# A change to a kernel

A Trainium2 kernel in Tile for eight cores. Each change is traced through the code before it is run; then its result is given, and at the end why.

## The inputs

From the reference program:

~~~python
kernel_name = 'mk_conv_preact_d1_conv_nchw256_336103'
~~~

The reference program's inputs, by name, type and shape, before any split over the cores:

~~~text
x: bfloat16 [32, 256, 56, 56]
L0_conv_qk_w: bfloat16 [512, 256]
L0_conv_v_w: bfloat16 [256, 256]
~~~

## The kernel

This version passes the check below.

~~~python
import concourse.bass as bass
from concourse import mybir
from concourse.libnrt import PhysicalAddress, get_dma_mask_from_physical
from concourse.masks import make_identity
from concourse.replica_groups import logical_to_physical_core_id
BF = mybir.dt.bfloat16
F32 = mybir.dt.float32
AF = mybir.ActivationFunctionType
OP = mybir.AluOpType
POOL = mybir.EngineType.Pool
NIMG = 4
HW = 3136
SLOTS = 3
PIECES = 32
EPS = 1e-5
SCALE = 64 ** (-0.5)
CENTER = 2.0 ** -32
SAFE = 62
ROOM = 2560.0 ** 2
def input_shard_spec():
    return {}
class Main:
    def __init__(self, tc, ins, outs):
        self.tc, self.nc = tc, tc.nc
        self.x, self.wqk, self.wv = ins["x"], ins["L0_conv_qk_w"], ins["L0_conv_v_w"]
        self.out = outs[0]
    def pools(self, es):
        tc = self.tc
        e = es.enter_context
        self.cst = e(tc.sbuf_pool(name="cst", bufs=1))
        self.xp = e(tc.sbuf_pool(name="xp", bufs=2))
        self.xt_p = e(tc.sbuf_pool(name="xt_p", bufs=3))
        self.up = e(tc.sbuf_pool(name="up", bufs=2))
        self.vp = e(tc.sbuf_pool(name="vp", bufs=3))
        self.np_ = e(tc.sbuf_pool(name="natp", bufs=5))
        self.pp = e(tc.sbuf_pool(name="pp", bufs=8))
        self.sp = e(tc.sbuf_pool(name="sp", bufs=2))
        self.one = e(tc.sbuf_pool(name="one", bufs=1))
        self.ps = e(tc.psum_pool(name="ps", bufs=1))
        self.turn = 0
    def consts(self):
        nc, cst, keep = self.nc, self.cst, self.keep
        self.ident = keep.tile([128, 128], BF, name="ident")
        make_identity(nc, self.ident[:])
        self.G = keep.tile([128, 128], F32, name="G")
        nc.vector.memset(self.G[:], 0.125)
        g3 = self.G[:].rearrange("p (g e) -> p g e", e=8)
        nc.gpsimd.affine_select(
            out=g3, in_=g3, compare_op=OP.is_ge, fill=0.0, base=0,
            pattern=[[-8, 16], [0, 8]], channel_multiplier=1,
        )
        nc.gpsimd.affine_select(
            out=g3, in_=g3, compare_op=OP.is_ge, fill=0.0, base=7,
            pattern=[[8, 16], [0, 8]], channel_multiplier=-1,
        )
        self.nhalf = keep.tile([128, 2], F32, name="nhalf")
        nc.vector.memset(self.nhalf[:], -0.5)
        self.worst = cst.tile([128, 196], BF, name="worst")
        nc.gpsimd.memset(self.worst[:], 1.0)
        self.sums = cst.tile([128, 16], F32, name="sums")
        self.group = 0
        self.ones = keep.tile([128, 128], BF, name="ones")
        nc.gpsimd.memset(self.ones[:], 1.0)
        self.flags = keep.tile([128, 7, 2], F32, name="flags")
        nc.vector.memset(self.flags[:], 1.0)
        self.sel = cst.tile([128, 4, 64], BF, name="sel")
        nc.vector.memset(self.sel[:], 0.0)
        nc.vector.memset(self.sel[0:49, 0, 8:64], 1.0)
        for i in range(8):
            o = 64 * (i % 2)
            nc.vector.memset(self.sel[o:o + 49, i // 2, i:i + 1], 1.0)
        self.B = cst.tile([128, 8, 64], BF, name="B")
        nc.vector.tensor_tensor(
            out=self.B[:],
            in0=self.ident[:, 0:8].unsqueeze(2).to_broadcast([128, 8, 64]),
            in1=self.ident[:, 64:72].unsqueeze(2).to_broadcast([128, 8, 64]),
            op=OP.add,
        )
        nc.vector.tensor_scalar(out=self.B[:], in0=self.B[:], scalar1=CENTER, scalar2=None, op0=OP.mult)
        self.v_buf = [[cst.tile([128, 4, 8, 2, 64], BF, name=f"v{x}{i}") for x in "rc"] for i in range(2)]
        for z in self.v_buf:
            for y in z:
                nc.gpsimd.memset(y[:].rearrange("p b j c m -> p (b j c) m")[:, :, 49:64], 0.0)
    def weights(self, exact=False):
        nc = self.nc
        xn = self.xp.tile([128, 2, HW], BF, name="xn")
        raw = xn[:, 0, 0:1536].rearrange("p (b c) -> p b c", b=6)
        nc.sync.dma_start(out=raw[:, 0:4, :], in_=self.wqk.rearrange("(b p) c -> p b c", p=128))
        nc.sync.dma_start(out=raw[:, 4:6, :], in_=self.wv.rearrange("(b p) c -> p b c", p=128))
        if not exact:
            self.WT = self.keep.tile([128, 2, 768], BF, name="WT")
            self.fits = self.keep.tile([128, 1], F32, name="fits")
            en = self.sp.tile([128, 2], BF, name="en")
            junk = xn[:, 1, 0:512]
            for i in range(2):
                nc.scalar.activation(
                    junk.rearrange("p (b c) -> p b c", b=2), raw[:, 2 * i:2 * i + 2, :], AF.Square,
                    accum_out=en[:, i:i + 1],
                )
            ps = self.psum("psE")[:, 0:2]
            nc.tensor.matmul(ps, self.ones[:], en[:], start=True, stop=True)
            tot = self.sp.tile([128, 2], F32, name="tot")
            nc.vector.tensor_copy(tot[:], ps)
            nc.vector.tensor_scalar(
                out=self.fits[:], in0=tot[:, 0:1], scalar1=tot[:, 1:2], scalar2=ROOM, op0=OP.mult, op1=OP.is_le
            )
        for ct in range(2):
            for b in range(6):
                ps = self.psum("psW", BF)
                nc.tensor.transpose(ps[:, 0:128], raw[:, b, ct * 128:(ct + 1) * 128], self.ident[:])
                dst = self.WT[:, ct, b * 128:(b + 1) * 128]
                if b < 2 and not exact:
                    nc.scalar.activation(dst, ps[:, 0:128], AF.Copy, scale=self.fits[:])
                else:
                    nc.scalar.copy(dst, ps[:, 0:128])
    def psum(self, name, dt=F32):
        self.turn += 1
        return self.ps.tile([128, 512 if dt == F32 else 1024], dt, name=name, tag=f"u{self.turn % 8}")
    def load(self, n):
        nc = self.nc
        xt = self.xt_p.tile([128, 2, HW], BF, name="xt")
        src = self.x[bass.ds(self.pid * NIMG + n, 1)].rearrange("o (t p) h w -> p (o t) (h w)", p=128)
        for ct in range(2):
            nc.sync.dma_start(out=xt[:, ct, :], in_=src[:, ct, :])
        return xt
    def norm_steps(self, xt, img, split=False):
        nc, sp = self.nc, self.sp
        bn = self.one.tile([128, 2, 7, 6], F32, name="bn")
        mv = sp.tile([128, 2, 2], F32, name="mv")
        def stat(ct, a):
            nc.vector.bn_stats(bn[:, ct, a, :], xt[:, ct, a * 448:(a + 1) * 448])
        def finish():
            nbn = 1 if split else 2
            for ct in range(nbn):
                nc.vector.bn_aggr(mv[:, ct, :], bn[:, ct].rearrange("p a s -> p (a s)"))
            sq = sp.tile([128, 2, 1], F32, name="sq")
            nc.vector.tensor_tensor(out=sq[:, 0:nbn], in0=mv[:, 0:nbn, 0:1], in1=mv[:, 0:nbn, 0:1], op=OP.mult)
            nc.vector.tensor_tensor(out=mv[:, 0:nbn, 1:2], in0=mv[:, 0:nbn, 1:2], in1=sq[:, 0:nbn], op=OP.add)
            if split:
                nc.vector.tensor_scalar(out=mv[:, 1, :], in0=sums[:], scalar1=1.0 / HW, scalar2=None, op0=OP.mult)
        def group():
            gp = self.psum("psG")[:, 0:512]
            nc.tensor.matmul(gp[:, 0:4], self.G[:], mv[:].rearrange("p a s -> p (a s)"), start=True, stop=True)
            gm = sp.tile([128, 2, 2], F32, name="gm")
            nc.vector.tensor_copy(gm[:].rearrange("p a s -> p (a s)"), gp[:, 0:4])
            var = sp.tile([128, 2, 1], F32, name="var")
            nc.vector.tensor_tensor(out=var[:], in0=gm[:, :, 0:1], in1=gm[:, :, 0:1], op=OP.mult)
            nc.vector.scalar_tensor_tensor(
                out=var[:], in0=gm[:, :, 1:2], scalar=EPS, in1=var[:], op0=OP.add, op1=OP.subtract
            )
            rs = sp.tile([128, 2, 1], F32, name="rs")
            nc.gpsimd.tensor_tensor(out=rs[:], in0=var[:], in1=self.nhalf[:].unsqueeze(2), op=OP.pow)
            nb = sp.tile([128, 2, 1], F32, name="nb")
            nc.vector.scalar_tensor_tensor(
                out=nb[:], in0=gm[:, :, 0:1], scalar=-1.0, in1=rs[:], op0=OP.mult, op1=OP.mult
            )
            img["xn"] = self.xp.tile([128, 2, HW], BF, name="xn")
            img["coef"] = rs, nb
        def scale(ct, sl=slice(0, HW)):
            rs, nb = img["coef"]
            nc.vector.tensor_scalar(
                out=img["xn"][:, ct, sl], in0=xt[:, ct, sl], scalar1=rs[:, ct, :], scalar2=nb[:, ct, :],
                op0=OP.mult, op1=OP.add,
            )
        if split:
            sums = sp.tile([128, 2], F32, name="sums")
            junk = self.xp.tile([128, 2, HW], BF, name="xn")
            nc.scalar.activation(junk[:, 1, :], xt[:, 1, :], AF.Square, accum_out=sums[:, 1:2])
            def total():
                nc.vector.tensor_scalar(
                    out=junk[:, 0, :], in0=xt[:, 1, :], scalar1=1.0, scalar2=0.0, op0=OP.mult, op1=OP.add,
                    accum_out=sums[:, 0:1],
                )
            def pieces():
                for sl in (slice(0, 896), slice(896, HW)):
                    for ct in range(2):
                        scale(ct, sl)
            return [lambda a=a: stat(0, a) for a in range(7)] + [total, finish, group, pieces]
        return [lambda ct=ct, a=a: stat(ct, a) for ct in range(2) for a in range(7)] + [
            finish, group, lambda: scale(0), lambda: scale(1)
        ]
    def proj_steps(self, u, img, order):
        nc, up = self.nc, self.up
        t = u["t"]
        first = u["n"] == 0 and t == 0
        vs = self.v_buf[(u["n"] * 2 + t) % 2]
        u["vr"], u["vc"] = vs
        def k_parts(a, s):
            z5 = u["kr"][:, 0:HW].rearrange("p (i j a b) -> p a i j b", i=8, j=8, a=7)[:, a]
            far = [(z5, s.rearrange("p (i b j) -> p i j b", i=8, b=7))]
            z5 = u["kc"][:, 0:HW].rearrange("p (i j a b) -> p i a j b", i=8, j=8, a=7)
            s4 = s.rearrange("p (r j b) -> p r j b", r=8, j=8)
            return far, [(z5[:, a, a:7], s4[:, 0:7 - a]), (z5[:, a + 1, 0:a + 1], s4[:, 7 - a:8])]
        def v_parts(a, s):
            s5 = s.rearrange("p (i c b j) -> p i c j b", i=4, c=2, b=7)
            far = [
                (vs[0][:, :, :, c, 7 * a:7 * a + 7].rearrange("p i j b -> p i j b"), s5[:, :, c]) for c in range(2)
            ]
            z = vs[1][:, :, :, :, 0:49].rearrange("p i j c (a b) -> p i c a j b", a=7)
            s4 = s.rearrange("p (r j b) -> p r j b", r=8, j=8)
            return far, [
                (z[:, a // 2, a % 2, a:7], s4[:, 0:7 - a]),
                (z[:, (a + 1) // 2, (a + 1) % 2, 0:a + 1], s4[:, 7 - a:8]),
            ]
        def step(which, a):
            if a == 0 and which == "k":
                for nm in ("kr", "kc"):
                    u[nm] = up.tile([128, HW + 16], BF, name=nm)
                    nc.gpsimd.memset(u[nm][:, HW:HW + 16], 0.0)
            elif a == 0 and which == "q":
                u["q"] = up.tile([128, HW], BF, name="q")
            ob = {"q": t, "k": 2 + t, "v": 4 + t}[which]
            ps = self.psum("psP")[:, 0:448]
            for ct in range(2):
                nc.tensor.matmul(
                    ps, self.WT[:, ct, ob * 128:(ob + 1) * 128],
                    img["xn"][:, ct, a * 448:(a + 1) * 448], start=(ct == 0), stop=(ct == 1),
                )
            if which == "q":
                nc.scalar.activation(u["q"][:, a * 448:(a + 1) * 448], ps, AF.Copy)
                return
            parts = k_parts if which == "k" else v_parts
            if first or (which == "k" and a in (3, 6)):
                far, near = parts(a, ps)
                for d, s in far + near:
                    if which == "v":
                        nc.scalar.activation(d, s, AF.Relu)
                    elif first:
                        nc.vector.tensor_copy(d, s)
                    else:
                        nc.scalar.activation(d, s, AF.Copy)
                return
            nat = self.np_.tile([128, 448], BF, name="nat")
            nc.scalar.activation(nat[:], ps, AF.Relu if which == "v" else AF.Copy)
            far, near = parts(a, nat[:])
            for d, s in far + near:
                nc.gpsimd.tensor_copy(d, s)
        return [lambda w=w, p=p: step(w, p) for w, p in order]
    def windows(self, u, kind, r, j):
        o = (r * 8 + j) * 49
        if kind == 0:
            q = u["q"][:].rearrange("p (a i b j) -> p i j a b", a=7, i=8, b=7)[:, r, j]
        else:
            q = u["q"][:].rearrange("p (i a j b) -> p i j a b", i=8, a=7, j=8)[:, r, j]
        return q, u["kr" if kind == 0 else "kc"][:, o:o + 64]
    def vt_step(self, u, kind, b):
        nc = self.nc
        u["vt", kind, b] = vt = [self.vp.tile([128, 8, 64], BF, name=f"vt{h}") for h in range(2)]
        v = u["vr" if kind == 0 else "vc"][:, b].rearrange("p j c m -> p j (c m)")
        ps = [self.psum("psV", BF) for _ in range(2)]
        for j in range(8):
            for h in range(2):
                i = slice(64 * h, 64 * h + 64)
                nc.tensor.transpose(ps[h][:, j * 64:(j + 1) * 64], v[i, j], self.ident[i, i])
        nc.vector.tensor_copy(vt[0][:].rearrange("p j d -> p (j d)"), ps[0][:, 0:512])
        nc.scalar.activation(vt[1][:].rearrange("p j d -> p (j d)"), ps[1][:, 0:512], AF.Copy)
    def s_step(self, u, kind, b):
        nc = self.nc
        S = [self.psum("psS") for _ in range(2)]
        for j in range(8):
            for h in range(2):
                for c in range(2):
                    q, k = self.windows(u, kind, 2 * b + c, j)
                    nc.tensor.matmul(
                        S[h][64 * c:64 * c + 64, j * 49:(j + 1) * 49], k[64 * h:64 * h + 64],
                        q[64 * h:64 * h + 64], start=True, stop=True, skip_group_check=True,
                    )
        u["P", kind, b] = P = [self.pp.tile([128, 392], BF, name=f"P{h}") for h in range(2)]
        for h in range(2):
            nc.scalar.activation(P[h][:], S[h][:, 0:392], AF.Exp, scale=SCALE)
    def den_step(self, u, kind):
        nc = self.nc
        D = self.psum("psD")
        for b in range(4):
            for h in range(2):
                nc.tensor.matmul(
                    D[64 * h:64 * h + 64, 0:392], self.sel[:, b, :], u["P", kind, b][h][:],
                    start=(b == 0), stop=(b == 3),
                )
        u["rec", kind] = rec = self.sp.tile([128, 392], BF, name="rec")
        def invert():
            ln = self.one.tile([128, 392], F32, name="ln")
            nc.scalar.activation(ln[:], D[:, 0:392], AF.Ln, scale=CENTER)
            nc.scalar.activation(
                rec[:], ln[:], AF.Exp, scale=-1.0, accum_out=self.sums[:, self.group:self.group + 1]
            )
            self.group += 1
            for z in (rec[:, 0:196], rec[:, 196:392]):
                w = self.worst[:].bitcast(mybir.dt.int16)
                nc.gpsimd.tensor_tensor(out=w, in0=w, in1=z.bitcast(mybir.dt.int16), op=OP.min)
        return invert
    def rb_step(self, u, kind, b):
        nc = self.nc
        rec, P = u["rec", kind], u["P", kind, b]
        rb = [self.psum("psR") for _ in range(2)]
        for h in range(2):
            i = slice(64 * h, 64 * h + 64)
            nc.tensor.matmul(
                rb[h][:, 0:392], self.B[i, 2 * b:2 * b + 2, :].rearrange("p c m -> p (c m)"), rec[i, :],
                start=True, stop=True,
            )
        for h in range(2):
            nc.vector.tensor_tensor(out=P[h][:], in0=P[h][:], in1=rb[h][:, 0:392], op=OP.mult)
    def av_step(self, u, kind, b):
        nc = self.nc
        P, vt = u["P", kind, b], u["vt", kind, b]
        o = [self.psum("psA") for _ in range(2)]
        for j in range(8):
            for c in range(2):
                for h in range(2):
                    oc = o[c][64 * h:64 * h + 64, 0:392]
                    if kind == 0:
                        oc = oc.rearrange("p (a b j) -> p j a b", a=7, b=7)[:, j]
                    else:
                        oc = oc.rearrange("p (a j b) -> p j a b", a=7, j=8)[:, j]
                    nc.tensor.matmul(
                        oc, vt[h][64 * c:64 * c + 49, j, :], P[h][64 * c:64 * c + 49, j * 49:(j + 1) * 49],
                        start=True, stop=True, skip_group_check=True,
                    )
        first = kind == u["kinds"][0]
        dst = u["to"][:]
        src = u["xt"][:, u["t"], :] if first else dst
        for c in range(2):
            r = 2 * b + c
            if kind == 0:
                v = "p (a i w) -> p i a w"
                d, s = (z.rearrange(v, a=7, i=8)[:, r] for z in (dst, src))
                o3 = o[c][:, 0:392].rearrange("p (a w) -> p a w", a=7)
            else:
                d, s = (z[:, 392 * r:392 * r + 392] for z in (dst, src))
                o3 = o[c][:, 0:392]
            nc.vector.tensor_tensor(out=d, in0=o3, in1=s, op=OP.add)
    def exchange(self, u=None, b=None):
        nc, tc, cc = self.nc, self.tc, self.cc
        came, free = cc.sems[0:SLOTS], cc.sems[SLOTS:2 * SLOTS]
        p = self.pieces
        take = len(self.sent) > self.taken
        give = max(self.given, SLOTS) <= (p + 1 if u else p) < PIECES
        for arm in tc.SwitchCoreId([POOL], n=128):
            r = arm.logical % 8
            l0 = arm.logical - r
            phys = [logical_to_physical_core_id(l0 + s) for s in range(8)]
            if r == 0:
                if p == 0:
                    cc.wait_entry_barrier(synchronizes=[z[:] for z in self.land] + [self.flags[:]])
                if take:
                    i = self.taken % SLOTS
                    masks = [get_dma_mask_from_physical(phys[s], phys[0]) for s in range(1, 8)]
                    cc.wait_inc(came[i], sum(bin(m).count("1") for m in masks), acquire=[self.land[i][:]])
                if give:
                    i = (p + 1 if u else p) % SLOTS
                    cc.remote_sem_update_broadcast(free[i], release=[self.land[i][:]])
                    cc.wait_inc(free[i], 2, acquire=[self.own[:]])
            elif u:
                if p >= SLOTS:
                    cc.wait_inc(free[p % SLOTS], 2, block_collective=True)
                pa = PhysicalAddress.from_phys(phys[0])
                cc.remote_dma(
                    self.land[p % SLOTS][:, r - 1, :], u["to"][:, 784 * b:784 * b + 784],
                    remote_sem=came[p % SLOTS], pid=pa.pnc, routing_id=pa.rid,
                    dma_engine_mask=get_dma_mask_from_physical(phys[r], phys[0]),
                )
        if take:
            self.store(self.taken, *self.sent[self.taken])
            self.taken += 1
        if give:
            self.given = (p + 1 if u else p) + 1
        if u:
            self.sent.append((u, b))
            self.pieces += 1
    def store(self, p, u, b):
        nc, tc = self.nc, self.tc
        n, t = u["n"], u["t"]
        sl = slice(784 * b, 784 * b + 784)
        with tc.If(self.pid == 0):
            o = self.out.rearrange("(s n) c h w -> c s n (h w)", n=NIMG)[t * 128:(t + 1) * 128, :, n, sl]
            nc.sync.dma_start(out=o[:, 0], in_=u["to"][:, sl])
            nc.sync.dma_start(out=o[:, 1:8], in_=self.land[p % SLOTS][:])
    def verdict(self):
        nc, tc, cc = self.nc, self.tc, self.cc
        sem = cc.sems[2 * SLOTS]
        ok = self.sp.tile([128, 16], F32, name="ok")
        nc.vector.tensor_scalar(out=ok[:], in0=self.sums[:], scalar1=2.0 ** SAFE, scalar2=None, op0=OP.is_le)
        low = self.sp.tile([128, 1], F32, name="low")
        nc.vector.tensor_reduce(out=low[:], in_=self.worst[:], axis=mybir.AxisListType.X, op=OP.min)
        self.mine = self.keep.tile([128, 2], F32, name="mine")
        nc.vector.tensor_reduce(out=self.mine[:, 0:1], in_=ok[:], axis=mybir.AxisListType.X, op=OP.min)
        nc.vector.tensor_scalar(
            out=self.mine[:, 1:2], in0=low[:], scalar1=2.0 ** -SAFE, scalar2=self.fits[:], op0=OP.is_ge, op1=OP.mult
        )
        for arm in tc.SwitchCoreId([POOL], n=128):
            r = arm.logical % 8
            l0 = arm.logical - r
            phys = [logical_to_physical_core_id(l0 + s) for s in range(8)]
            if r == 0:
                masks = [get_dma_mask_from_physical(phys[s], phys[0]) for s in range(1, 8)]
                cc.wait_inc(sem, sum(bin(m).count("1") for m in masks), acquire=[self.flags[:]])
            else:
                pa = PhysicalAddress.from_phys(phys[0])
                cc.remote_dma(
                    self.flags[:, r - 1, :], self.mine[:], remote_sem=sem, pid=pa.pnc, routing_id=pa.rid,
                    dma_engine_mask=get_dma_mask_from_physical(phys[r], phys[0]),
                )
    def judge(self):
        nc, keep = self.nc, self.keep
        low = keep.tile([128, 2], F32, name="low")
        nc.vector.tensor_reduce(
            out=low[:, 0:1], in_=self.flags[:].rearrange("p r s -> p (r s)"), axis=mybir.AxisListType.X, op=OP.min
        )
        nc.vector.tensor_reduce(out=low[:, 1:2], in_=self.mine[:], axis=mybir.AxisListType.X, op=OP.min)
        good = keep.tile([128, 1], BF, name="good")
        nc.vector.tensor_tensor(out=good[:], in0=low[:, 0:1], in1=low[:, 1:2], op=OP.mult)
        ps = self.psum("psF")
        nc.tensor.matmul(ps[0:1, 0:1], good[:], self.ones[:, 0:1], start=True, stop=True)
        self.bad = keep.tile([1, 1], mybir.dt.int32, name="bad")
        nc.vector.tensor_scalar(
            out=self.bad[:], in0=ps[0:1, 0:1], scalar1=-1.0, scalar2=128.0, op0=OP.mult, op1=OP.add
        )
    def exact(self):
        nc, tc = self.nc, self.tc
        from contextlib import ExitStack
        bad = nc.values_load(self.bad[0:1, 0:1], min_val=0, max_val=128)
        with tc.If(bad > 0), ExitStack() as es:
            e = es.enter_context
            self.xp = self.xt_p = self.up = e(tc.sbuf_pool(name="ex", bufs=1))
            self.sp = e(tc.sbuf_pool(name="es", bufs=2))
            self.one = self.sp
            self.ps = e(tc.psum_pool(name="eps", bufs=1))
            self.turn = 0
            self.weights(exact=True)
            with tc.For_i(0, 8 * NIMG, 1) as i:
                self.exact_image(i)
    def exact_image(self, i):
        nc, ex, sp = self.nc, self.up, self.sp
        X = mybir.AxisListType.X
        self.turn = 0
        xt = ex.tile([128, 2, HW], BF, name="xt")
        nc.sync.dma_start(
            out=xt[:], in_=self.x[bass.ds(i, 1)].rearrange("o (t p) h w -> p (o t) (h w)", p=128)
        )
        img = {}
        for s in self.norm_steps(xt, img):
            s()
        to = ex.tile([128, 2, HW], F32, name="sum")
        fin = ex.tile([128, 2, HW], BF, name="fin")
        for t in range(2):
            qkv = []
            for w in range(3):
                z = ex.tile([128, HW], BF, name=f"z{w}")
                for a in range(7):
                    ps = self.psum("psP")[:, 0:448]
                    for ct in range(2):
                        nc.tensor.matmul(
                            ps, self.WT[:, ct, (2 * w + t) * 128:(2 * w + t + 1) * 128],
                            img["xn"][:, ct, a * 448:(a + 1) * 448], start=(ct == 0), stop=(ct == 1),
                        )
                    nc.scalar.activation(z[:, a * 448:(a + 1) * 448], ps, AF.Relu if w == 2 else AF.Copy)
                qkv.append(z)
            nc.vector.tensor_copy(to[:, t, :], xt[:, t, :])
            for kind in range(2):
                pat = "p (a i b j) -> p i j a b" if kind == 0 else "p (i a j b) -> p i j a b"
                view = lambda z: z.rearrange(pat, i=8, j=8, a=7)
                for r in range(8):
                    q, k, v = (view(z[:])[:, r] for z in qkv)
                    qw, vw = (ex.tile([128, 8, 49], BF, name=f"w{n}") for n in "qv")
                    for w, z in ((qw, q), (vw, v)):
                        w4 = w[:].rearrange("p j (a b) -> p j a b", a=7)
                        for a in range(7):
                            nc.gpsimd.tensor_copy(w4[:, :, a], z[:, :, a])
                    o = self.psum("psA")
                    for h in range(2):
                        p = slice(64 * h, 64 * h + 64)
                        S = self.psum("psS")[0:49, 0:392]
                        for j in range(8):
                            nc.tensor.matmul(S[:, 49 * j:49 * j + 49], qw[p, j], k[p, j], start=True, stop=True)
                        S3 = S.rearrange("p (j m) -> p j m", j=8)
                        st = sp.tile([49, 3, 8], F32, name="st")
                        nc.vector.tensor_reduce(out=st[:, 0], in_=S3, axis=X, op=OP.max)
                        E = sp.tile([49, 8, 49], F32, name="E")
                        nc.vector.tensor_tensor(
                            out=E[:], in0=S3, in1=st[:, 0].unsqueeze(2).to_broadcast([49, 8, 49]), op=OP.subtract
                        )
                        nc.scalar.activation(E[:], E[:], AF.Exp, scale=SCALE)
                        nc.vector.tensor_reduce(out=st[:, 1], in_=E[:], axis=X, op=OP.add)
                        nc.vector.reciprocal(st[:, 2], st[:, 1])
                        P = sp.tile([49, 8, 49], BF, name="P")
                        nc.vector.tensor_tensor(
                            out=P[:], in0=E[:], in1=st[:, 2].unsqueeze(2).to_broadcast([49, 8, 49]), op=OP.mult
                        )
                        tp, tv = self.psum("psT", BF), self.psum("psV", BF)
                        for j in range(8):
                            nc.tensor.transpose(tp[0:49, 50 * j:50 * j + 49], P[:, j], self.ident[0:49, 0:49])
                            nc.tensor.transpose(tv[0:49, 64 * j:64 * j + 64], vw[p, j], self.ident[p, p])
                        PT = sp.tile([49, 400], BF, name="PT")
                        nc.vector.tensor_copy(
                            PT[:].rearrange("p (j m) -> p j m", j=8)[:, :, 0:49],
                            tp[0:49, 0:400].rearrange("p (j m) -> p j m", j=8)[:, :, 0:49],
                        )
                        VT = sp.tile([49, 512], BF, name="VT")
                        nc.scalar.copy(VT[:], tv[0:49, 0:512])
                        for j in range(8):
                            nc.tensor.matmul(
                                o[p, 49 * j:49 * j + 49], VT[:, 64 * j:64 * j + 64], PT[:, 50 * j:50 * j + 49],
                                start=True, stop=True,
                            )
                    d = view(to[:, t, :])[:, r]
                    o4 = o[:, 0:392].rearrange("p (j a b) -> p j a b", j=8, a=7)
                    for a in range(7):
                        nc.vector.tensor_tensor(out=d[:, :, a], in0=o4[:, :, a], in1=d[:, :, a], op=OP.add)
            nc.scalar.copy(fin[:, t, :], to[:, t, :])
        nc.sync.dma_start(
            out=self.out[bass.ds(i, 1)].rearrange("o (t p) h w -> p (o t) (h w)", p=128), in_=fin[:]
        )
    def run(self):
        from contextlib import ExitStack
        nc, tc = self.nc, self.tc
        with ExitStack() as outer:
          outer.enter_context(nc.allow_low_precision(reason="bf16 reciprocals of fp32 sums"))
          self.keep = outer.enter_context(tc.sbuf_pool(name="keep", bufs=1))
          with ExitStack() as es:
            self.pools(es)
            self.pid = nc.sync.partition_id()
            nc.scalar.preload_act_table_set("natural_log_exp_and_others")
            self.consts()
            self.own = self.cst.tile([128, 1], BF, name="own")
            nc.vector.memset(self.own[:], 0.0)
            self.land = [self.cst.tile([128, 7, 784], BF, name=f"land{i}") for i in range(SLOTS)]
            self.cc = es.enter_context(tc.collective(
                replica_groups=[list(range(8))], shared_outs=[z[:] for z in self.land] + [self.flags[:]],
                sems=2 * SLOTS + 1,
            ))
            with tc.manual_schedule(engines={
                mybir.EngineType.PE, mybir.EngineType.Activation, mybir.EngineType.DVE, POOL
            }):
                self.body()
          self.exact()
    def body(self):
        imgs = [{} for _ in range(NIMG)]
        imgs[0]["xt"] = self.load(0)
        self.weights()
        for s in self.norm_steps(imgs[0]["xt"], imgs[0], True):
            s()
        units = [dict(n=n, t=t, kinds=(0, 1)) for n in range(NIMG) for t in range(2)]
        units[0]["kinds"] = (1, 0)
        by_chunk = [(w, a) for a in range(7) for w in ("k", "q", "v")]
        by_kind = [(w, a) for w in ("k", "q", "v") for a in range(7)]
        todo = self.proj_steps(units[0], imgs[0], by_chunk)
        for s in todo[0:6]:
            s()
        todo = todo[6:]
        batches = [(u, k, b) for u in units for k in u["kinds"] for b in range(4)]
        N = len(batches)
        plan = {}
        for m in range(1, NIMG):
            for i in range(18):
                at = min(i // 3, 7) + (i > 15) if m == 1 else 16 * (m - 1) - 8 + min(i, 13) + max(0, i - 15)
                plan.setdefault(at, []).append((m, i))
        steps_of = {}
        def load(m):
            imgs[m]["xt"] = self.load(m)
            steps_of[m] = self.norm_steps(imgs[m]["xt"], imgs[m])
        load(1)
        load(2)
        events = {}
        self.pieces = self.taken = self.given = 0
        self.sent = []
        last = 0
        for ui, u in enumerate(units):
            for b in range(4):
                last = max(last + 1.5, 8 * ui + (15 if ui == 0 else 12 + b))
                events.setdefault(int(last), []).append((u, b))
            if 8 * ui + 20 > last + 2:
                last += 1.5
                events.setdefault(int(last), []).append(())
        for g in range(N + 12):
            for e in events.get(g, []):
                self.exchange(*e)
            steps = []
            if g < N:
                u, k, b = batches[g]
                it, ui = g % 8, g // 8
                if it == 0:
                    u["xt"] = imgs[u["n"]]["xt"]
                    u["to"] = self.up.tile([128, HW], BF, name="to")
                    if ui > 0 and ui + 1 < len(units):
                        todo = self.proj_steps(units[ui + 1], imgs[units[ui + 1]["n"]], by_kind)
                if ui == 0 and it == 3:
                    todo = self.proj_steps(units[1], imgs[0], by_kind)
                cnt = (3, 6, 6, 5, 5, 4, 4, 3)[it] if ui == 0 else (2, 3, 3, 3, 2, 3, 3, 2)[it]
                steps, todo = todo[0:cnt], todo[cnt:]
                if g == 20:
                    load(3)
                if g < 3:
                    for s in steps:
                        s()
                    steps = []
                self.s_step(u, k, b)
            if 0 <= g - 7 < N:
                self.av_step(*batches[g - 7])
            now = plan.get(g, [])
            for m, i in now:
                if i != 15:
                    steps_of[m][i]()
            for s in steps:
                s()
            for m, i in now:
                if i == 15:
                    steps_of[m][i]()
            invert = self.den_step(*batches[g - 1][0:2]) if g % 4 == 0 and 0 < g <= N else None
            if 0 <= g - 5 < N:
                self.vt_step(*batches[g - 5])
            if invert:
                invert()
            if 0 <= g - 5 < N:
                self.rb_step(*batches[g - 5])
            if g == N + 2:
                self.verdict()
        self.exchange()
        self.judge()
def kernel(tc, ins, outs):
    Main(tc, ins, outs).run()
~~~

## The check

Each version is built for the chip and then run in the instruction-level simulator with its race detector on. The run must end, and the outputs must be finite and agree with the reference within bounds. A version can fail by a data race, a semaphore race, a deadlock, NaN or inf, wrong values, a read of memory that it has not written, or a refusal by the build. The simulator fills memory that was never written with NaN and refuses most reads of bytes that still belong to an earlier tile. Tile gives a tile its slot at its first write; tiles of one tag take their slots in the order in which the code first writes them, while other ready work may be reordered; a deadlock over slots is found when the kernel is built.

## Change 1, to the kernel above

~~~diff
--- before.py
+++ after.py
@@ -53,8 +53,6 @@
             out=g3, in_=g3, compare_op=OP.is_ge, fill=0.0, base=7,
             pattern=[[8, 16], [0, 8]], channel_multiplier=-1,
         )
-        self.nhalf = keep.tile([128, 2], F32, name="nhalf")
-        nc.vector.memset(self.nhalf[:], -0.5)
         self.worst = cst.tile([128, 196], BF, name="worst")
         nc.gpsimd.memset(self.worst[:], 1.0)
         self.sums = cst.tile([128, 16], F32, name="sums")
@@ -81,7 +79,7 @@
         for z in self.v_buf:
             for y in z:
                 nc.gpsimd.memset(y[:].rearrange("p b j c m -> p (b j c) m")[:, :, 49:64], 0.0)
-    def weights(self, exact=False):
+    def weight_steps(self, exact=False):
         nc = self.nc
         xn = self.xp.tile([128, 2, HW], BF, name="xn")
         raw = xn[:, 0, 0:1536].rearrange("p (b c) -> p b c", b=6)
@@ -90,11 +88,22 @@
         if not exact:
             self.WT = self.keep.tile([128, 2, 768], BF, name="WT")
             self.fits = self.keep.tile([128, 1], F32, name="fits")
+        turned = []
+        def transpose():
+            for lo, hi in ((0, 2), (2, 6)):
+                ps = self.psum("psW", BF)
+                for ct in range(2):
+                    for b in range(lo, hi):
+                        i = ct * (hi - lo) + b - lo
+                        nc.tensor.transpose(
+                            ps[:, i * 128:(i + 1) * 128], raw[:, b, ct * 128:(ct + 1) * 128], self.ident[:]
+                        )
+                turned.append(ps[:, 0:(hi - lo) * 256].rearrange("p (c f) -> p c f", c=2))
+        def energy():
             en = self.sp.tile([128, 2], BF, name="en")
-            junk = xn[:, 1, 0:512]
             for i in range(2):
                 nc.scalar.activation(
-                    junk.rearrange("p (b c) -> p b c", b=2), raw[:, 2 * i:2 * i + 2, :], AF.Square,
+                    xn[:, 1, 0:512].rearrange("p (b c) -> p b c", b=2), raw[:, 2 * i:2 * i + 2, :], AF.Square,
                     accum_out=en[:, i:i + 1],
                 )
             ps = self.psum("psE")[:, 0:2]
@@ -104,18 +113,16 @@
             nc.vector.tensor_scalar(
                 out=self.fits[:], in0=tot[:, 0:1], scalar1=tot[:, 1:2], scalar2=ROOM, op0=OP.mult, op1=OP.is_le
             )
-        for ct in range(2):
-            for b in range(6):
-                ps = self.psum("psW", BF)
-                nc.tensor.transpose(ps[:, 0:128], raw[:, b, ct * 128:(ct + 1) * 128], self.ident[:])
-                dst = self.WT[:, ct, b * 128:(b + 1) * 128]
-                if b < 2 and not exact:
-                    nc.scalar.activation(dst, ps[:, 0:128], AF.Copy, scale=self.fits[:])
-                else:
-                    nc.scalar.copy(dst, ps[:, 0:128])
+        def write():
+            nc.vector.tensor_copy(self.WT[:, :, 256:768], turned[1])
+            if exact:
+                nc.scalar.copy(self.WT[:, :, 0:256], turned[0])
+            else:
+                nc.scalar.activation(self.WT[:, :, 0:256], turned[0], AF.Copy, scale=self.fits[:])
+        return transpose, energy, write
     def psum(self, name, dt=F32):
         self.turn += 1
-        return self.ps.tile([128, 512 if dt == F32 else 1024], dt, name=name, tag=f"u{self.turn % 8}")
+        return self.ps.tile([128, 512 if dt == F32 else 1024], dt, name=name, tag=f"u{self.turn % 6}")
     def load(self, n):
         nc = self.nc
         xt = self.xt_p.tile([128, 2, HW], BF, name="xt")
@@ -149,7 +156,8 @@
                 out=var[:], in0=gm[:, :, 1:2], scalar=EPS, in1=var[:], op0=OP.add, op1=OP.subtract
             )
             rs = sp.tile([128, 2, 1], F32, name="rs")
-            nc.gpsimd.tensor_tensor(out=rs[:], in0=var[:], in1=self.nhalf[:].unsqueeze(2), op=OP.pow)
+            nc.scalar.activation(rs[:], var[:], AF.Ln)
+            nc.scalar.activation(rs[:], rs[:], AF.Exp, scale=-0.5)
             nb = sp.tile([128, 2, 1], F32, name="nb")
             nc.vector.scalar_tensor_tensor(
                 out=nb[:], in0=gm[:, :, 0:1], scalar=-1.0, in1=rs[:], op0=OP.mult, op1=OP.mult
@@ -220,15 +228,16 @@
                 nc.scalar.activation(u["q"][:, a * 448:(a + 1) * 448], ps, AF.Copy)
                 return
             parts = k_parts if which == "k" else v_parts
-            if first or (which == "k" and a in (3, 6)):
+            if first or (which == "k" and a == 3):
                 far, near = parts(a, ps)
+                on_act = not first or a % 2 == 1
                 for d, s in far + near:
-                    if which == "v":
-                        nc.scalar.activation(d, s, AF.Relu)
-                    elif first:
+                    if on_act:
+                        nc.scalar.activation(d, s, AF.Relu if which == "v" else AF.Copy)
+                    elif which == "v":
+                        nc.vector.tensor_scalar(out=d, in0=s, scalar1=0.0, scalar2=None, op0=OP.max)
+                    else:
                         nc.vector.tensor_copy(d, s)
-                    else:
-                        nc.scalar.activation(d, s, AF.Copy)
                 return
             nat = self.np_.tile([128, 448], BF, name="nat")
             nc.scalar.activation(nat[:], ps, AF.Relu if which == "v" else AF.Copy)
@@ -252,37 +261,39 @@
             for h in range(2):
                 i = slice(64 * h, 64 * h + 64)
                 nc.tensor.transpose(ps[h][:, j * 64:(j + 1) * 64], v[i, j], self.ident[i, i])
-        nc.vector.tensor_copy(vt[0][:].rearrange("p j d -> p (j d)"), ps[0][:, 0:512])
+        if b == 1:
+            nc.scalar.activation(vt[0][:].rearrange("p j d -> p (j d)"), ps[0][:, 0:512], AF.Copy)
+        else:
+            nc.vector.tensor_copy(vt[0][:].rearrange("p j d -> p (j d)"), ps[0][:, 0:512])
         nc.scalar.activation(vt[1][:].rearrange("p j d -> p (j d)"), ps[1][:, 0:512], AF.Copy)
     def s_step(self, u, kind, b):
         nc = self.nc
-        S = [self.psum("psS") for _ in range(2)]
+        S = self.ps.tile([128, 2, 512], F32, name="psS")
         for j in range(8):
             for h in range(2):
                 for c in range(2):
                     q, k = self.windows(u, kind, 2 * b + c, j)
                     nc.tensor.matmul(
-                        S[h][64 * c:64 * c + 64, j * 49:(j + 1) * 49], k[64 * h:64 * h + 64],
+                        S[64 * c:64 * c + 64, h, j * 49:(j + 1) * 49], k[64 * h:64 * h + 64],
                         q[64 * h:64 * h + 64], start=True, stop=True, skip_group_check=True,
                     )
-        u["P", kind, b] = P = [self.pp.tile([128, 392], BF, name=f"P{h}") for h in range(2)]
-        for h in range(2):
-            nc.scalar.activation(P[h][:], S[h][:, 0:392], AF.Exp, scale=SCALE)
+        u["P", kind, b] = P = self.pp.tile([128, 2, 392], BF, name="P0")
+        nc.scalar.activation(P[:], S[:, :, 0:392], AF.Exp, scale=SCALE)
     def den_step(self, u, kind):
         nc = self.nc
         D = self.psum("psD")
         for b in range(4):
             for h in range(2):
                 nc.tensor.matmul(
-                    D[64 * h:64 * h + 64, 0:392], self.sel[:, b, :], u["P", kind, b][h][:],
+                    D[64 * h:64 * h + 64, 0:392], self.sel[:, b, :], u["P", kind, b][:, h],
                     start=(b == 0), stop=(b == 3),
                 )
         u["rec", kind] = rec = self.sp.tile([128, 392], BF, name="rec")
         def invert():
-            ln = self.one.tile([128, 392], F32, name="ln")
-            nc.scalar.activation(ln[:], D[:, 0:392], AF.Ln, scale=CENTER)
+            ln = D[:, 0:392]
+            nc.scalar.activation(ln, D[:, 0:392], AF.Ln, scale=CENTER)
             nc.scalar.activation(
-                rec[:], ln[:], AF.Exp, scale=-1.0, accum_out=self.sums[:, self.group:self.group + 1]
+                rec[:], ln, AF.Exp, scale=-1.0, accum_out=self.sums[:, self.group:self.group + 1]
             )
             self.group += 1
             for z in (rec[:, 0:196], rec[:, 196:392]):
@@ -300,7 +311,7 @@
                 start=True, stop=True,
             )
         for h in range(2):
-            nc.vector.tensor_tensor(out=P[h][:], in0=P[h][:], in1=rb[h][:, 0:392], op=OP.mult)
+            nc.vector.tensor_tensor(out=P[:, h], in0=P[:, h], in1=rb[h][:, 0:392], op=OP.mult)
     def av_step(self, u, kind, b):
         nc = self.nc
         P, vt = u["P", kind, b], u["vt", kind, b]
@@ -314,7 +325,7 @@
                     else:
                         oc = oc.rearrange("p (a j b) -> p j a b", a=7, j=8)[:, j]
                     nc.tensor.matmul(
-                        oc, vt[h][64 * c:64 * c + 49, j, :], P[h][64 * c:64 * c + 49, j * 49:(j + 1) * 49],
+                        oc, vt[h][64 * c:64 * c + 49, j, :], P[64 * c:64 * c + 49, h, j * 49:(j + 1) * 49],
                         start=True, stop=True, skip_group_check=True,
                     )
         first = kind == u["kinds"][0]
@@ -427,7 +438,9 @@
             self.one = self.sp
             self.ps = e(tc.psum_pool(name="eps", bufs=1))
             self.turn = 0
-            self.weights(exact=True)
+            transpose, _, write = self.weight_steps(exact=True)
+            transpose()
+            write()
             with tc.For_i(0, 8 * NIMG, 1) as i:
                 self.exact_image(i)
     def exact_image(self, i):
@@ -537,17 +550,21 @@
     def body(self):
         imgs = [{} for _ in range(NIMG)]
         imgs[0]["xt"] = self.load(0)
-        self.weights()
-        for s in self.norm_steps(imgs[0]["xt"], imgs[0], True):
+        transpose, energy, write = self.weight_steps()
+        norm = self.norm_steps(imgs[0]["xt"], imgs[0], True)
+        transpose()
+        for s in norm[:9]:
             s()
+        energy()
+        norm[9]()
+        write()
+        norm[10]()
         units = [dict(n=n, t=t, kinds=(0, 1)) for n in range(NIMG) for t in range(2)]
         units[0]["kinds"] = (1, 0)
-        by_chunk = [(w, a) for a in range(7) for w in ("k", "q", "v")]
         by_kind = [(w, a) for w in ("k", "q", "v") for a in range(7)]
-        todo = self.proj_steps(units[0], imgs[0], by_chunk)
-        for s in todo[0:6]:
-            s()
-        todo = todo[6:]
+        head = [("k", 0), ("k", 1), ("q", 0), ("q", 1), ("k", 2), ("q", 2), ("k", 3), ("q", 3)]
+        head += [(w, a) for a in range(4, 7) for w in ("k", "q")]
+        todo = self.proj_steps(units[0], imgs[0], head + by_kind[14:])
         batches = [(u, k, b) for u in units for k in u["kinds"] for b in range(4)]
         N = len(batches)
         plan = {}
@@ -567,7 +584,7 @@
         last = 0
         for ui, u in enumerate(units):
             for b in range(4):
-                last = max(last + 1.5, 8 * ui + (15 if ui == 0 else 12 + b))
+                last = max(last + (2 if ui < 2 else 1.5), 8 * ui + (15 if ui == 0 else 12 + b))
                 events.setdefault(int(last), []).append((u, b))
             if 8 * ui + 20 > last + 2:
                 last += 1.5
@@ -582,15 +599,13 @@
                 if it == 0:
                     u["xt"] = imgs[u["n"]]["xt"]
                     u["to"] = self.up.tile([128, HW], BF, name="to")
-                    if ui > 0 and ui + 1 < len(units):
-                        todo = self.proj_steps(units[ui + 1], imgs[units[ui + 1]["n"]], by_kind)
-                if ui == 0 and it == 3:
-                    todo = self.proj_steps(units[1], imgs[0], by_kind)
-                cnt = (3, 6, 6, 5, 5, 4, 4, 3)[it] if ui == 0 else (2, 3, 3, 3, 2, 3, 3, 2)[it]
+                    if ui + 1 < len(units):
+                        todo = todo + self.proj_steps(units[ui + 1], imgs[units[ui + 1]["n"]], by_kind)
+                cnt = (5, 3, 4, 4, 6, 6, 6, 5)[it] if ui == 0 else (2, 3, 3, 3, 2, 3, 3, 2)[it]
                 steps, todo = todo[0:cnt], todo[cnt:]
                 if g == 20:
                     load(3)
-                if g < 3:
+                if g < 4:
                     for s in steps:
                         s()
                     steps = []
~~~

### Trace

1. Hunks in order.
 - `consts`: the `nhalf` tile goes.
 - `weights` becomes `weight_steps`, returning `transpose, energy, write`. Twelve `psW` tiles become two, and `WT` is written by two copies.
 - `psum`: tags go from `turn % 8` to `turn % 6`.
 - `group`: `pow` on Pool becomes Ln then Exp on ScalarE into `rs`.
 - `proj_steps`: the direct path is split between ScalarE and VectorE, and only a == 3 stays direct for later k.
 - `vt_step`: the copy for b == 1 moves to ScalarE.
 - `s_step`: one two-bank `psS` tile with its own tag, and one `P0` tile [128, 2, 392].
 - `den_step`, `rb_step`, `av_step`: indexing of P, and `ln` in place in D.
 - `exact`: calls `transpose()` and `write()`.
 - `body`: head order, `cnt`, `g < 4`, event spacing.

2. PSUM space. The main pool has tags u0 to u5, one 2 KiB bank each, plus `psS` at 2·512·4 = 4 KiB, two banks. With `bufs=1` that is 8 banks of 8. SBUF does not grow: eight `P0` of 1568 bytes replace eight pairs of 784, and `ln` and `nhalf` are gone. Space closes.

3. Start of `body`. Is a `psW` tile overwritten before `write()`? `transpose` takes turns 1 and 2, `norm[:9]` (seven stats, `total`, `finish`) takes none, `energy` takes 3, `group` takes 4. `write` reads turns 1 and 2, so no tag repeats. Tile `turned[1]` holds 8·128 = 1024 bf16 columns, one bank, and views as [128, 2, 512], matching `WT[:, :, 256:768]`. `turned[0]` is [128, 2, 256]. `fits` is written in `energy` before `write` uses it as scale. Closed.

4. The `xn` tag has two slots. First writes run: weights' raw by DMA, `junk` by Square, then `img["xn"]` in `norm[10]`, which takes the weights' slot. The readers of raw (transposes and `energy`) are issued earlier. Closed.

5. Ln and Exp for `rs`. `var` holds variance plus EPS, positive, and exp(−0.5·ln v) equals v^−0.5. The preloaded set holds both functions, as the Trainium skill's ScalarE page says of `natural_log_exp_and_others`. `self.nhalf` has no remaining reader in the changed lines. Closed.

6. `s_step` operands. Each matmul stays in bank h, columns j·49 to at most 392. The Exp reads `S[:, :, 0:392]` over two banks; the Trainium skill (advanced details) says one instruction may read several PSUM banks on TRN2. `psS` has one buffer, so the next batch waits for this Exp, which depends on nothing later. `ln` in D is a 4-byte ScalarE write into PSUM, which the PSUM page allows. D is at turn t and `psV` at t+1 and t+2 before `invert`, so D is not overtaken. Closed.

7. First trips of the projections. At g=0 five steps run before `s_step`: k0, k1, q0, q1, k2. Kind 1, b=0 needs rows 0 to 13 (chunks 0, 1). The 64-wide k read spills 15 elements into window 2, rows 14 to 16, chunk 2 at most. Those are written. At g=1: q2, k3, q3 cover rows up to 30. At g=2: k4, q4, k5, q5 cover rows up to 44. At g=3: k6, q6, v0, v1, still before `s_step` through `g < 4`. At g=4 the remaining v2 to v6 run, ahead of the first `vt_step` at g=5. Closed.

8. Carry between units. The unit-0 counts sum to 39 against 21 + 21 steps, leaving three v steps. They run at g=8 (two) and g=9 (one), and unit 1's first `vt_step` is at g=13. Unit 2's k0 starts at g=9, after image 1's `scale` at g=6. The last unit's three leftovers run at g=56 and 57, before its `vt_step` at g=61. Closed.

9. Exchange events. Unit 0 sends at 15, 17, 19, 21 and unit 1 at 23, 25, 27, 29, all after the data: unit 0's last `av_step` is at g=14 and unit 1's batches finish at 19 to 22. The give and take counters depend only on call order. Unit 2 starts at 30.5 and the extra call first appears after unit 3 (44 > 41 + 2). Closed.

10. `exact_image` uses the same `psum`. Are any tiles there held across six allocations? Per r: `o = self.psum("psA")` takes turn t. Then, for each h, `S`, then `tp, tv`. For h=0: S t+1, tp t+2, tv t+3. For h=1: S t+4, tp t+5, tv t+6. With `% 6`, t+6 has the tag of t. So `tv` of h=1 carries the tag of `o`, with one buffer.

11. Concrete trip: projections for t=0 take 3·7 = 21 turns after `group`'s one, so `o` for kind 0, r=0 is turn 23, tag u5. Then S 24 (u0), tp 25 (u1), tv 26 (u2), S 27 (u3), tp 28 (u4), tv 29 (u5). The old `% 8` gave 23 → 7 and 29 → 5, distinct. The collision holds for every r, since it depends only on the difference 6.

12. Is `o` released by then? `o` gets its slot at its first write, the h=0 matmuls into `o[p, ...]` with p = 0:64. Its later accessors are the h=1 matmuls into p = 64:128 and the seven `tensor_tensor` adds reading `o4`. The release of `o` waits for all of them. The h=1 matmuls read `VT`, which `nc.scalar.copy(VT[:], tv[0:49, 0:512])` fills from `tv`. `tv`'s first write is `nc.tensor.transpose(tv[0:49, ...], vw[p, j], ...)`, needing the u5 slot.

13. Cycle: `tv` write waits for release of `o`; release of `o` waits for the h=1 matmul; that matmul waits for `VT`, which waits for `tv`. Can reordering break it? The h=1 matmuls need their own `VT`, so no order does. Could `tv` take the slot first? Tiles of one tag are first written in code order, with `o` earlier, and `o` precedes it.

14. Does the runtime branch hide this? `exact()` stands under `tc.If(bad > 0)`, whose body is always traced and scheduled, so the build meets the cycle even if the simulator would never take the branch. The pool `eps` has `bufs=1`, so there is no second u5 slot.

15. Weighing. The main path, operands, space and exchange close. The fallback path has a certain slot cycle, independent of schedule, met when the kernel is built. Forecast: deadlock over the PSUM slot shared by `o` and the second `tv` in `exact_image`.

Verdict before the run: it deadlocks (chance of passing: 4 in 100).

### Result

The version deadlocked.

~~~text
concourse.bass_interp.DeadlockException: Deadlock detected!
Tile wv_16986 (needed by I-16994, InstTensorCopy from kernel.py::482) is waiting for a slot of tag 'wv' (without tag= or offset=, a tile's tag is its name) of pool 'ex' (bufs=1); all of that tag's slots are held by wv_16866.
Tile psV_16949 (needed by I-16951, InstMatmult from kernel.py::506) is waiting for a slot of tag 'u5' of pool 'eps' (bufs=1); all of that tag's slots are held by psA_16881.
Tile wq_17225 (needed by I-17227, InstTensorCopy from kernel.py::482) is waiting for a slot of tag 'wq' (without tag= or offset=, a tile's tag is its name) of pool 'ex' (bufs=1); all of that tag's slots are held by wq_17105.
If the tiles on a line above must be live at the same time, raise bufs= for their tag or give some of them another tag.
Core 0, ins I-16953, InstMatmult from kernel.py::506 deadlocked waiting for instruction I-16951, InstMatmult from kernel.py::506 to start in instruction I-16953
Core 0, ins I-16955, InstMatmult from kernel.py::506 deadlocked waiting for instruction I-16951, InstMatmult from kernel.py::506 to start in instruction I-16955
Core 0, ins I-16959, InstMatmult from kernel.py::506 deadlocked waiting for instruction I-16957, Inst
~~~

## Trying a fix

Steps 10 to 13 found this: psV_16949 is the second `tv`, waiting for tag u5 of pool eps, which psA_16881, the row's `o`, holds. The repair must separate tags six turns apart in eps, where no two-bank `psS` tile takes space.

~~~diff
--- before.py
+++ after.py
@@ -38,4 +38,5 @@
         self.one = e(tc.sbuf_pool(name="one", bufs=1))
         self.ps = e(tc.psum_pool(name="ps", bufs=1))
+        self.tags = 6
         self.turn = 0
     def consts(self):
@@ -123,5 +124,5 @@
     def psum(self, name, dt=F32):
         self.turn += 1
-        return self.ps.tile([128, 512 if dt == F32 else 1024], dt, name=name, tag=f"u{self.turn % 6}")
+        return self.ps.tile([128, 512 if dt == F32 else 1024], dt, name=name, tag=f"u{self.turn % self.tags}")
     def load(self, n):
         nc = self.nc
@@ -438,4 +439,5 @@
             self.one = self.sp
             self.ps = e(tc.psum_pool(name="eps", bufs=1))
+            self.tags = 8
             self.turn = 0
             transpose, _, write = self.weight_steps(exact=True)
~~~

With eight tags in eps, `o` at turn 23 takes u7 and the second `tv` at 29 takes u5, so the cycle is gone. The main pool closes before `exact()`, so eps has all eight banks. The main pool keeps six tags plus the two banks of `psS`. The remaining risk is a fault of the main path that the deadlock hid, such as a read across two banks or a changed exchange time. Chance of passing: 86 in 100.

The patched version was refused by the build.

~~~text
(TensorTensor: I-598)Source Kernel "test_kernel:timed_kernel"File "kernel.py",line 302 [ERROR] [NCC_EBIR039] Integer operation min with dtype int16 not supported on Pool engine - This operation/dtype combination is not supported on Pool engine. Bitwise ops (and, or, xor, not) are only supported on DVE for 32-bit integers. abs_value_int is a unary op and not valid for TensorTensor.
~~~

### A second try, on top of the first

The slot deadlock no longer shows; a build refusal that it hid does. The message puts I-598, a TensorTensor, at line 302 of kernel.py and refuses min with dtype int16 on Pool. The only such operation printed is in `invert`, where `nc.gpsimd.tensor_tensor(... op=OP.min)` folds the two halves of `rec` into `worst` through int16 views. Change 1 leaves that line alone, and the starting kernel holds it too; the message does not show why it was accepted there. A repair must supply the same minimum in a form the build accepts. `rec` comes from Exp and `worst` starts at 1.0, so neither is negative and ordinary bf16 min orders them as their int16 patterns do. VectorE already takes a min over bf16 `worst` in `verdict`. No other Pool integer arithmetic is printed.

~~~diff
--- before.py
+++ after.py
@@ -299,6 +299,5 @@
             self.group += 1
             for z in (rec[:, 0:196], rec[:, 196:392]):
-                w = self.worst[:].bitcast(mybir.dt.int16)
-                nc.gpsimd.tensor_tensor(out=w, in0=w, in1=z.bitcast(mybir.dt.int16), op=OP.min)
+                nc.vector.tensor_tensor(out=self.worst[:], in0=self.worst[:], in1=z, op=OP.min)
         return invert
     def rb_step(self, u, kind, b):
~~~

The refused pair of engine and dtype is gone. A NaN in `rec` still reaches `sums` through the accumulator output, so the verdict keeps that guard. VectorE now waits at this point for the Exp, whose matmuls and Ln are issued earlier, so no cycle forms. No space is added. The risk left is another build refusal or a numeric fault that the two earlier failures hid. Chance of passing: 82 in 100.

The patched version passed the check.

The run confirms both patches: the tag cycle is gone and the build accepts the bf16 minimum; it does not show how either does on a chip. The patches cure both faults for the check and keep the two-bank `psS`, with six tags in the main pool. What is given up is the minimum on Pool: VectorE now does it, in its own order. The fallback in `exact` is now built, but nothing printed shows that the run entered it.

## Why change 1 failed

The rule that decides the deadlock comes from the check's text and the message: a tag's only slot stays held until its tile's last access, and the next tile of that tag waits for it. The wait becomes a deadlock because the last accesses of `o` need the second `tv`, which is the tile that waits. Before the change `% 8` protected the unchanged `exact_image`, because seven allocations in a row got seven different tags.

The second rule comes from the build's refusal: Pool takes no integer min on int16 in a `tensor_tensor`. The line that breaks it is as old as the starting kernel, which is given as passing. Neither the code nor the message shows why it was accepted there, so the refusal is not put down to change 1. A floating-point min over the same non-negative bf16 values gives the same result.

On a chip. The build stops while the instructions are being ordered, so no program exists and nothing reaches a chip.

The trace in hindsight. The forecast was right, and for the real cause. Step 10 decided it by counting seven allocations per r, step 11 put two of them on one tag, and steps 12 and 13 closed the cycle. The trace did not foresee the later refusal of the int16 minimum, a line that no hunk of the change touches.

The 30 and 44 of step 7 are the last rows that the windows need, spill included. The chunks written by then reach rows 31 and 47, so its conclusion stands.

The patched version passes with the `weight_steps`, the Ln and Exp `rs`, the reordered head, the in-place `ln`, the event times and the two-bank `psS` of steps 2 to 9 unchanged, which settles those doubts for the simulator.

To carry over. When a change shrinks the number of rotating single-buffer tags, count the allocations made while the longest-held tile is live in every function that uses the allocator, including a fallback under `tc.If`. Where a tag repeats in that span, ask whether any remaining access of the held tile must come after a use of the new one: if so, it is a deadlock, and if not, the new tile may only have to wait.
